# Three median-gated group-norm layers, then a two-way column convolution scan

A Trainium2 kernel in raw Bass, and a series of changes to it. Each change is traced through the code, then its result is given.

The vector and scalar engines share the per-plane means and variances of `x_sb`, with the maxima taken by the vector engine, tile by tile as the loads arrive, and leave them in `mean_var` and `stat`. For each of three layers the tensor engine averages over groups and transposes copies of the normalised statistics into `ps_values`. Five counting rounds on the scalar and vector engines then narrow a threshold, and the two middle values give the median behind a cubic, sigmoid-gated update. The scan multiplies each column state, split into `s_hi` and `s_lo`, by the weights `w_hi` and `w_lo`, first up and then down the columns, with bias and PReLU applied by the scalar and vector engines. Counting semaphores order the engines, and `link` makes the vector engine wait for its own result where the next instruction needs it.

## The inputs

The reference program's inputs, by name, type and shape:

~~~text
x: float32 [4, 1024, 32, 32]
L0_conv_cfc_w: float32 [1024, 3]
L0_conv_bn_w: float32 [1024]
L0_conv_bn_b: float32 [1024]
L1_conv_cfc_w: float32 [1024, 3]
L1_conv_bn_w: float32 [1024]
L1_conv_bn_b: float32 [1024]
L2_conv_cfc_w: float32 [1024, 3]
L2_conv_bn_w: float32 [1024]
L2_conv_bn_b: float32 [1024]
L3_conv_conv_w: float32 [1024, 1024, 1, 9]
L3_conv_conv_b: float32 [1024]
L3_conv_prelu_a: float32 []
~~~

## The kernel

This version passes the check below.

~~~python
import concourse.bass as bass
from concourse import mybir
from contextlib import ExitStack
import itertools
def gated_norm_and_column_scan_kernel(nc, x_cols, w_t, gate_params, conv_bias, prelu_slope, out_cols):
    fp32 = mybir.dt.float32
    fp32r = mybir.dt.float32r
    bf16 = mybir.dt.bfloat16
    i32 = mybir.dt.int32
    ALU = mybir.AluOpType
    ACT = mybir.ActivationFunctionType
    AX = mybir.AxisListType
    P, CT, COLS, NH = x_cols.shape
    N = 4
    H = NH // N
    C = CT * P
    PIX = H * COLS
    LAYERS = gate_params.shape[1]
    GROUP = C // 32
    NSTAT = 3
    MEDIAN_RANK = C * NSTAT // 2 - 1
    GN_EPS = 1e-5
    BN_DIV = 1.0 / (1.0 + 1e-5) ** 0.5
    HALF = C // 2
    STEPS = 2 * (COLS - 1)
    SEARCH_LO, SEARCH_WIDTH = -149 / 256, 2.0
    MARKS = P // N
    CELLS = [32, 32, 32, 32, 16]
    ROUNDS = len(CELLS)
    STEP = [SEARCH_WIDTH / 32 ** (k + 1) for k in range(ROUNDS - 1)]
    STEP.append(STEP[-1] / CELLS[-1])
    VALUES = NSTAT * CT
    SPREAD = VALUES * P
    ACT_SHARE = SPREAD // 2
    BIG = 1e30
    COPY_COL = COLS - 4
    WARM_UPS = 11
    ctx = ExitStack()
    with ctx:
        def sb(name, shape, dt=fp32):
            return ctx.enter_context(nc.sbuf_tensor(name, shape, dt))
        def pb(name, shape, dt=fp32):
            return ctx.enter_context(nc.psum_tensor(name, shape, dt))
        def sem(name):
            return ctx.enter_context(nc.semaphore(name))
        x_sb = sb("x_sb", [P, CT, COLS, NH])
        w_hi = sb("w_hi", [P, CT, C], fp32r)
        landing = ExitStack()
        w_raw = landing.enter_context(nc.sbuf_tensor("w_raw", [P, CT, C], fp32))
        landing.close()
        w_lo = sb("w_lo", [P, CT, C], fp32r)
        stage = sb("stage", [P, CT * NH])
        ident = sb("ident", [P, P])
        a_scale = sb("a_scale", [P, N, CT])
        a_shift = sb("a_shift", [P, N, CT])
        g_scale = sb("g_scale", [P, N, CT])
        g_shift = sb("g_shift", [P, N, CT])
        bias = sb("bias", [P, CT])
        neg_bias = sb("neg_bias", [P, CT])
        slope = sb("slope", [P, 1])
        neg_slope = sb("neg_slope", [P, 1])
        scratch = ExitStack()
        def tmp(name, shape, dt=fp32):
            return scratch.enter_context(nc.sbuf_tensor(name, shape, dt))
        bn_parts = tmp("bn_parts", [P, CT, N, 2, 6])
        half_max = tmp("half_max", [P, 2, N, CT])
        mean_div = tmp("mean_div", [P, N, CT])
        mean_var = tmp("mean_var", [P, N, CT, 2])
        stat = tmp("stat", [P, N, NSTAT, CT])
        unit = tmp("unit", [P, N, NSTAT, CT])
        tall = tmp("tall", [P, N, NSTAT, CT])
        cube = tmp("cube", [P, N, NSTAT + 1, CT])
        below_flags = tmp("below_flags", [P, SPREAD - ACT_SHARE], mybir.dt.uint8)
        params = tmp("params", [P, LAYERS, NSTAT + 2, CT])
        group_ones = tmp("group_ones", [P, P])
        ones_bf = tmp("ones_bf", [P, P], bf16)
        ones = tmp("ones", [P, P])
        blocks_bf = tmp("blocks_bf", [P, P], bf16)
        places = tmp("places", [P, N])
        tick = tmp("tick", [P, 1])
        thr = tmp("thr", [P, ROUNDS])
        advance = tmp("advance", [P, ROUNDS])
        base = tmp("base", [P, ROUNDS + 1])
        last_step = tmp("last_step", [P, N])
        lo_by_image = tmp("lo_by_image", [P, N])
        below = tmp("below", [P, ROUNDS])
        balance = tmp("balance", [P, ROUNDS])
        excess = tmp("excess", [P, 1])
        under = tmp("under", [P, 1], bf16)
        under_steps = tmp("under_steps", [P, 2, N], bf16)
        spread = tmp("spread", [P, 2, N, VALUES])
        tops = tmp("tops", [P, 2 * N])
        middle = tmp("middle", [2 * N, 1])
        fold = tmp("fold", [2 * N, N])
        halves = tmp("halves", [2 * N, N])
        rstd = tmp("rstd", [P, 2, N, CT])
        var = tmp("var", [P, 2, N, CT])
        t1 = tmp("t1", [P, 2, N, CT])
        t2 = tmp("t2", [P, 2, N, CT])
        gate = tmp("gate", [P, N, CT])
        grow = tmp("grow", [P, N, CT])
        pull = tmp("pull", [P, N, CT])
        scaled = tmp("scaled", [P, N, CT])
        scratch.close()
        s_hi = sb("s_hi", [P, CT, NH], fp32r)
        s_lo = sb("s_lo", [P, CT, NH], fp32r)
        act_buf = sb("act_buf", [P, HALF])
        spreading = ExitStack()
        ps_values = spreading.enter_context(nc.psum_tensor("ps_values", [P, SPREAD], fp32))
        spreading.close()
        ps_prods = pb("ps_prods", [P, 2 * HALF])
        ps_prod = [ps_prods[:, c * HALF:(c + 1) * HALF] for c in range(2)]
        ps_turns = pb("ps_turns", [P, 2 * 512])
        ps_turn = [ps_turns[:, r * 512:(r + 1) * 512] for r in range(2)]
        ps_below = pb("ps_below", [P, 2 * 512])
        ps_group = pb("ps_group", [P, 512])
        ps_means = ps_group[:, 0:N * CT]
        ps_cell = ps_group[:, 64:65]
        ps_floors = ps_group[:, 128:128 + 2 * N]
        ps_second = pb("ps_second", [P, 512])
        ps_var = ps_second[:, 0:N * CT]
        ps_mid = ps_second[:, 64:64 + P]
        ps_med = ps_second[:, 256:256 + N]
        ps_warm = ps_below[:, 0:512]
        x_loaded = [[sem(f"x_loaded{ct}_{b}") for b in range(2)] for ct in range(CT)]
        act_summed = sem("act_summed")
        act_shift_done = sem("act_shift_done")
        params_loaded = sem("params_loaded")
        folded = sem("folded")
        masks_started = sem("masks_started")
        masks_ready = sem("masks_ready")
        w_loaded = [sem(f"w_loaded{ct}") for ct in range(CT)]
        w_hi_done = sem("w_hi_done")
        w_lo_done = sem("w_lo_done")
        dve_link = sem("dve_link")
        means_asked = sem("means_asked")
        means_given = sem("means_given")
        vars_asked = sem("vars_asked")
        vars_given = sem("vars_given")
        consts_ready = sem("consts_ready")
        unit_ready = sem("unit_ready")
        dve_copied = sem("dve_copied")
        act_copied = sem("act_copied")
        pool_copied = sem("pool_copied")
        x_back = sem("x_back")
        spread_low = sem("spread_low")
        spread_high = sem("spread_high")
        thr_ready = sem("thr_ready")
        base_ready = sem("base_ready")
        lo_ready = sem("lo_ready")
        act_counted = sem("act_counted")
        below_ready = sem("below_ready")
        under_ready = sem("under_ready")
        cells_counted = sem("cells_counted")
        floors_ready = sem("floors_ready")
        tops_ready = sem("tops_ready")
        tops_turned = sem("tops_turned")
        median_ready = sem("median_ready")
        median_spread = sem("median_spread")
        logits_ready = sem("logits_ready")
        gates_ready = sem("gates_ready")
        product_done = sem("product_done")
        raw_copied = sem("raw_copied")
        transposed = sem("transposed")
        biased = sem("biased")
        negated = sem("negated")
        above_added = sem("above_added")
        column_added = sem("column_added")
        hi_written = sem("hi_written")
        state_ready = sem("state_ready")
        a_state_read = sem("a_state_read")
        norm_scaled = sem("norm_scaled")
        norm_ready = sem("norm_ready")
        x_again = sem("x_again")
        gates_folded = sem("gates_folded")
        spare_scaled = sem("spare_scaled")
        spare_ready = sem("spare_ready")
        out_scaled = sem("out_scaled")
        out_shifted = sem("out_shifted")
        out_ready = sem("out_ready")
        out_stored = sem("out_stored")
        block = ctx.enter_context(nc.Block())
        W_LOADS = 2 * CT
        MASKS = 4
        CONSTS = 4 + ROUNDS - 1
        def w_half(tile, h):
            return tile[:, h // 2, (h % 2) * HALF:(h % 2 + 1) * HALF]
        def over_rows(v, cts=CT):
            return v[:, :, :].rearrange("p n c -> p c n").unsqueeze(3).broadcast_to([P, cts, N, H])
        def column(w, ct0=0, cts=CT):
            return x_sb[:, ct0:ct0 + cts, bass.ds(w, 1), :].rearrange("p c w m -> p c (w m)")
        def by_image(col):
            return col.rearrange("p c (n h) -> p c n h", n=N)
        waste = [t[:, :].rearrange("p (w h) -> p w h", w=COLS) for t in (ps_prods, ps_turns)]
        def vector_images(ct):
            return 2 - ct % 2
        act_passes = 1 + sum(2 * (N - vector_images(ct)) for ct in range(CT))
        def copies(k, c0):
            col = x_sb[:, c0:c0 + 4, COPY_COL + k, :].rearrange("p c (n j) -> p c n j", n=N)
            each = unit[:, :, k, c0:c0 + 4].rearrange("p n c -> p c n").unsqueeze(3).broadcast_to([P, 4, N, MARKS])
            return col, each
        act_signs = stage[:, 0:ACT_SHARE // 2].bitcast(bf16)
        stage_col = stage[:, :].rearrange("p (c m) -> p c m", c=CT)
        spare_col = column(COLS - 1)
        @block.sync
        def _(sp):
            for ct in range(CT):
                for b in range(2):
                    cols = slice(b * COLS // 2, (b + 1) * COLS // 2)
                    sp.dma_start(x_sb[:, ct, cols, :], x_cols[:, ct, cols, :]).then_inc(x_loaded[ct][b], 16)
            for ct in range(CT):
                sp.dma_start(w_raw[:, ct, :], w_t[:, ct, :]).then_inc(w_loaded[ct], 16)
            sp.wait_ge(spread_high, LAYERS)
            sp.dma_start(x_sb[:, :, COPY_COL:COLS, :], x_cols[:, :, COPY_COL:COLS, :]).then_inc(x_back, 16)
            sp.wait_ge(median_spread, LAYERS)
            sp.dma_start(stage_col, x_cols[:, :, COLS - 1, :]).then_inc(x_again, 16)
            with sp.Fori(0, COLS - 2) as b:
                w = COLS - 1 - b
                sp.compute_val(w)
                sp.wait_ge(out_ready, b + 1)
                sp.dma_start(stage_col, x_cols[:, :, bass.ds(w - 1, 1), :].rearrange("p c w m -> p c (w m)"))\
                    .then_inc(x_again, 16)
                sp.dma_start(out_cols[bass.ds(w, 1)].rearrange("w p (c m) -> p c (w m)", c=CT), column(w))\
                    .then_inc(out_stored, 16)
            sp.wait_ge(out_stored, (COLS - 2) * 16)
            sp.dma_start(spare_col, x_cols[:, :, 0, :]).then_inc(x_again, 16)
            sp.wait_ge(out_ready, COLS - 1)
            sp.dma_start(out_cols[1].rearrange("p (c m) -> p c m", c=CT), column(1)).then_inc(out_stored, 16)
            for c in range(2):
                half = slice(4 * c, 4 * c + 4)
                sp.wait_ge(out_ready, COLS + c)
                sp.dma_start(out_cols[0].rearrange("p (c m) -> p c m", c=CT)[:, half, :], column(0, 4 * c, 4))\
                    .then_inc(out_stored, 16)
            sp.wait_ge(out_stored, (COLS + 1) * 16)
        @block.gpsimd
        def _(pool):
            pool.memset(ident[:, :], 0.0).then_inc(masks_started, 1)
            pool.memset(group_ones[:, :], 1.0 / GROUP).then_inc(masks_started, 1)
            pool.memset(ones_bf[:, :], 1.0).then_inc(masks_ready, 1)
            pool.memset(ones[:, :], 1.0).then_inc(masks_ready, 1)
            pool.wait_ge(masks_started, 2)
            pool.affine_select(out=ident[:, :], in_=ident[:, :], compare_op=ALU.not_equal, fill=1.0,
                               base=0, pattern=[[-1, P]], channel_multiplier=1).then_inc(masks_ready, 1)
            quads = P // GROUP
            by_group = group_ones[:, :].rearrange("p (q c) -> p q c", q=quads)
            pool.affine_select(out=by_group, in_=by_group, compare_op=ALU.is_ge, fill=0.0,
                               base=0, pattern=[[-GROUP, quads], [0, GROUP]], channel_multiplier=1)\
                .then_inc(masks_started, 1)
            pool.wait_ge(masks_started, 3)
            pool.affine_select(out=by_group, in_=by_group, compare_op=ALU.is_ge, fill=0.0,
                               base=GROUP - 1, pattern=[[GROUP, quads], [0, GROUP]], channel_multiplier=-1)\
                .then_inc(masks_ready, 1)
            pool.wait_ge(masks_ready, MASKS)
            pool.tensor_scalar(blocks_bf[:, :], group_ones[:, :], float(GROUP), 0.0, ALU.mult, ALU.add)\
                .then_inc(consts_ready, 1)
            image_of = group_ones[:, :].rearrange("p (n j) -> p n j", n=N)[:, :, 0]
            pool.tensor_scalar(last_step[:, :], image_of, GROUP * STEP[-1], 0.0, ALU.mult, ALU.add)\
                .then_inc(consts_ready, 1)
            pool.iota(places[:, :], [[-MARKS, N]], base=1, channel_multiplier=1,
                      allow_small_or_imprecise_dtypes=True).then_inc(masks_started, 1)
            pool.wait_ge(masks_started, 4)
            pool.tensor_tensor(places[:, :], places[:, :], image_of, ALU.mult).then_inc(masks_started, 1)
            pool.wait_ge(masks_started, 5)
            pool.tensor_tensor(places[:, 0:2], places[:, 0:2], places[:, 2:4], ALU.add).then_inc(masks_started, 1)
            pool.wait_ge(masks_started, 6)
            pool.tensor_tensor(places[:, 0:1], places[:, 0:1], places[:, 1:2], ALU.add).then_inc(masks_started, 1)
            pool.wait_ge(masks_started, 7)
            pool.tensor_scalar(tick[:, :], places[:, 0:1], float(GROUP), 0.0, ALU.mult, ALU.add).then_inc(masks_started, 1)
            pool.wait_ge(masks_started, 8)
            pool.tensor_scalar(thr[:, 0:1], tick[:, :], STEP[0], SEARCH_LO, ALU.mult, ALU.add)\
                .then_inc(consts_ready, 1)
            pool.tensor_scalar(base[:, 1:2], tick[:, :], STEP[1], SEARCH_LO, ALU.mult, ALU.add)\
                .then_inc(consts_ready, 1)
            for k in range(1, ROUNDS):
                step_on = STEP[k + 1] - STEP[k] if k < ROUNDS - 1 else -STEP[k]
                pool.tensor_scalar(advance[:, k:k + 1], tick[:, :], step_on, 0.0, ALU.mult, ALU.add)\
                    .then_inc(consts_ready, 1)
            pool.wait_ge(params_loaded, 48)
            pool.tensor_scalar(neg_bias[:, :], bias[:, :], -1.0, 0.0, ALU.mult, ALU.add).then_inc(folded, 1)
            pool.tensor_scalar(neg_slope[:, :], slope[:, :], -1.0, 0.0, ALU.mult, ALU.add).then_inc(folded, 1)
            for layer in range(LAYERS):
                pool.tensor_scalar(params[:, layer, NSTAT, :], params[:, layer, NSTAT, :], BN_DIV, 0.0,
                                   ALU.mult, ALU.add).then_inc(folded, 1)
                pool.wait_ge(folded, 2 * layer + 3)
                pool.tensor_tensor(params[:, layer, 0:NSTAT, :], params[:, layer, 0:NSTAT, :],
                                   params[:, layer, NSTAT, :].unsqueeze(1).broadcast_to([P, NSTAT, CT]),
                                   ALU.mult).then_inc(folded, 1)
            pool.wait_ge(consts_ready, CONSTS)
            w_halves = iter(range(W_LOADS))
            def split_low():
                for h in itertools.islice(w_halves, 1):
                    pool.wait_ge(w_hi_done, h // 2 + 1)
                    pool.tensor_tensor(w_half(w_lo, h), w_half(w_raw, h), w_half(w_hi, h).bitcast(fp32), ALU.subtract)\
                        .then_inc(w_lo_done, 1)
            for layer in range(LAYERS):
                pool.wait_ge(unit_ready, 2 * layer + 2)
                pool.tensor_copy(*copies(2, 4)).then_inc(pool_copied, 1)
                pool.wait_ge(spread_high, layer + 1)
                if layer > 0:
                    split_low()
                split_low()
                for k in range(1, ROUNDS):
                    pool.wait_ge(thr_ready, layer * (ROUNDS - 1) + k)
                    pool.tensor_tensor(base[:, k + 1:k + 2], thr[:, k:k + 1], advance[:, k:k + 1], ALU.add)\
                        .then_inc(base_ready, 1)
                    if k == ROUNDS - 1:
                        pool.wait_ge(base_ready, (layer + 1) * (ROUNDS - 1))
                        firsts = ident[:, :].rearrange("p (n j) -> p n j", n=N)[:, :, 0]
                        pool.tensor_scalar(lo_by_image[:, :], firsts, base[:, ROUNDS:ROUNDS + 1], 0.0, ALU.mult, ALU.add)\
                            .then_inc(lo_ready, 1)
                    split_low()
            pool.wait_ge(gates_folded, 1)
            pool.wait_ge(x_again, COLS * 16)
            pool.tensor_tensor(by_image(spare_col), by_image(spare_col), over_rows(a_scale), ALU.mult)\
                .then_inc(spare_scaled, 1)
            pool.wait_ge(spare_scaled, 1)
            pool.tensor_tensor(by_image(spare_col), by_image(spare_col), over_rows(a_shift), ALU.add)\
                .then_inc(spare_ready, 1)
        @block.scalar
        def _(act):
            act.dma_start(params[:, :, :, :], gate_params).then_inc(params_loaded, 16)
            act.dma_start(bias[:, :], conv_bias).then_inc(params_loaded, 16)
            act.dma_start(slope[:, :], prelu_slope.partition_broadcast(P)).then_inc(params_loaded, 16)
            act.wait_ge(masks_ready, 2)
            act.activation(ps_prods[0:2 * N, 0:1], ones[0:2 * N, 0:1], ACT.Sigmoid).then_inc(act_summed, 1)
            passes = 1
            def plane_sum(n, ct, func, out, **affine):
                nonlocal passes
                if passes >= 2:
                    act.wait_ge(act_summed, passes - 1)
                act.activation(waste[passes % 2], x_sb[:, ct, :, n * H:(n + 1) * H], func,
                               accum_out=out, **affine).then_inc(act_summed, 1)
                passes += 1
            for ct in range(CT):
                for b in range(2):
                    act.wait_ge(x_loaded[ct][b], 16)
                mine = range(vector_images(ct), N)
                for n in mine:
                    plane_sum(n, ct, ACT.Copy, mean_var[:, n, ct, 0:1], scale=1.0 / PIX)
                act.wait_ge(act_summed, passes)
                act.activation(mean_div[:, mine[0]:N, ct], mean_var[:, mine[0]:N, ct, 0], ACT.Copy,
                               scale=-PIX ** -0.5).then_inc(act_shift_done, 1)
                act.wait_ge(act_shift_done, ct + 1)
                for n in mine:
                    plane_sum(n, ct, ACT.Square, mean_var[:, n, ct, 1:2], scale=PIX ** -0.5,
                              bias=mean_div[:, n, ct:ct + 1])
            w_tiles = iter(range(CT))
            def split_high(count):
                for ct in itertools.islice(w_tiles, count):
                    act.wait_ge(w_loaded[ct], 16)
                    act.activation(w_hi[:, ct, :], w_raw[:, ct, :], ACT.Copy).then_inc(w_hi_done, 1)
            def count_signs(layer, k):
                act.activation(act_signs, ps_values[:, 0:ACT_SHARE], ACT.Sign, bias=thr[:, k:k + 1], scale=-1.0,
                               accum_out=balance[:, k:k + 1]).then_inc(act_counted, 1)
            split_high(3)
            act.wait_ge(consts_ready, CONSTS)
            for layer in range(LAYERS):
                act.wait_ge(unit_ready, 2 * layer + 1)
                for c0 in (0, 4):
                    act.activation(*copies(0, c0), ACT.Copy).then_inc(act_copied, 1)
                act.wait_ge(unit_ready, 2 * layer + 2)
                act.activation(*copies(2, 0), ACT.Copy).then_inc(act_copied, 1)
                act.wait_ge(spread_low, layer + 1)
                if layer > 0:
                    act.wait_ge(act_counted, layer * ROUNDS)
                count_signs(layer, 0)
                for k in range(1, ROUNDS):
                    act.wait_ge(thr_ready, layer * (ROUNDS - 1) + k)
                    act.wait_ge(act_counted, layer * ROUNDS + k)
                    count_signs(layer, k)
                act.wait_ge(logits_ready, layer + 1)
                act.activation(gate[:, :, :], gate[:, :, :], ACT.Sigmoid).then_inc(gates_ready, 1)
                split_high(3)
            act.wait_ge(params_loaded, 48)
            act.wait_ge(folded, 2)
            with act.Fori(0, STEPS) as i:
                for c in range(2):
                    act.wait_ge(product_done, i * 2 + (c + 1))
                    for r in range(2):
                        half = slice(r * 256, r * 256 + 256)
                        act.wait_ge(column_added, i * 4 + (2 * c + r + 3))
                        act.activation(act_buf[:, half], ps_prod[c][:, half], ACT.Copy).then_inc(raw_copied, 1)
                    for r in range(2):
                        act.wait_ge(transposed, i * 4 + (2 * c + r + 1))
                        for j in range(2):
                            ct = 4 * c + 2 * r + j
                            last = act.activation(act_buf[:, (2 * r + j) * P:(2 * r + j + 1) * P],
                                                  ps_turn[r][:, j * P:(j + 1) * P], ACT.Identity,
                                                  bias=bias[:, ct:ct + 1])
                        last.then_inc(biased, 1)
                        for j in range(2):
                            ct = 4 * c + 2 * r + j
                            last = act.activation(ps_below[:, r * 512 + j * P:r * 512 + (j + 1) * P],
                                                  ps_turn[r][:, j * P:(j + 1) * P], ACT.Relu,
                                                  bias=neg_bias[:, ct:ct + 1], scale=-1.0)
                        last.then_inc(negated, 1)
        @block.tensor
        def _(pe):
            pe.wait_ge(masks_ready, MASKS)
            pe.wait_ge(consts_ready, CONSTS)
            def keep_warm(count, bank):
                for _ in range(count):
                    pe.matmul(bank[:, :], ones_bf[:, :], ones_bf[:, :].unsqueeze(1).broadcast_to([P, 4, P]), start=True, stop=True)
            pe.wait_ge(act_summed, act_passes - 4)
            keep_warm(10, ps_warm)
            for layer in range(LAYERS + 1):
                pe.wait_ge(means_asked, layer + 1)
                pe.matmul(ps_means, group_ones[:, :], stat[:, :, 0, :], start=True, stop=True)\
                    .then_inc(means_given, 1)
                keep_warm(1, ps_warm)
                pe.wait_ge(vars_asked, layer + 1)
                pe.matmul(ps_var, group_ones[:, :], t1[:, 0, :, :].rearrange("p n c -> p (n c)"),
                          start=True, stop=True).then_inc(vars_given, 1)
                if layer == LAYERS:
                    break
                keep_warm(8, ps_warm)
                for s in range(VALUES):
                    k, c = divmod(s, CT)
                    if s == 0:
                        pe.wait_ge(act_copied, 3 * layer + 1)
                    if s == 4:
                        pe.wait_ge(act_copied, 3 * layer + 2)
                    if s == 8:
                        pe.wait_ge(dve_copied, 2 * layer + 1)
                    if s == 12:
                        pe.wait_ge(dve_copied, 2 * layer + 2)
                    if s == 16:
                        pe.wait_ge(act_copied, 3 * layer + 3)
                    if s == 20:
                        pe.wait_ge(pool_copied, layer + 1)
                    last = pe.transpose(ps_values[:, s * P:(s + 1) * P], x_sb[:, c, COPY_COL + k, :], ident[:, :])
                    if s == ACT_SHARE // P - 1:
                        last.then_inc(spread_low, 1)
                last.then_inc(spread_high, 1)
                keep_warm(3, ps_second)
                for k in range(ROUNDS - 1):
                    pe.wait_ge(under_ready, layer * (ROUNDS - 1) + k + 1)
                    pe.matmul(ps_cell, blocks_bf[:, :], under[:, :], start=True, stop=True).then_inc(cells_counted, 1)
                    if k < ROUNDS - 2:
                        keep_warm(4, ps_second)
                pe.wait_ge(lo_ready, layer + 1)
                pe.matmul(ps_floors, ones[:, :], lo_by_image[:, :].unsqueeze(1).broadcast_to([P, 2, N]),
                          start=True, stop=False)
                pe.wait_ge(below_ready, layer + 1)
                pe.matmul(ps_floors, ones_bf[:, :], under_steps[:, :, :].rearrange("p u n -> p (u n)"),
                          start=False, stop=True).then_inc(floors_ready, 1)
                pe.wait_ge(tops_ready, layer + 1)
                pe.matmul(ps_mid[0:2 * N, 0:P], tops[:, :], ident[:, :], start=True, stop=True)\
                    .then_inc(tops_turned, 1)
                pe.wait_ge(median_ready, layer + 1)
                pe.matmul(ps_med, ones[0:2 * N, :], halves[:, :], start=True, stop=True)\
                    .then_inc(median_spread, 1)
                keep_warm(4, ps_warm)
            pe.wait_ge(w_lo_done, W_LOADS)
            for _ in range(WARM_UPS):
                pe.matmul(ps_warm, w_hi[:, 0, 0:P], w_hi[:, 0, 0:HALF], start=True, stop=True)
            def unit_products(c, k, between=None):
                w_cols = slice(c * HALF, (c + 1) * HALF)
                pe.matmul(ps_prod[c], s_hi[:, k, :], w_hi[:, k, w_cols], start=(k == 0), stop=False)
                if between:
                    between()
                pe.matmul(ps_prod[c], s_hi[:, k, :], w_lo[:, k, w_cols], start=False, stop=False)
                return pe.matmul(ps_prod[c], s_lo[:, k, :], w_hi[:, k, w_cols],
                                 start=False, stop=(k == CT - 1))
            def turn(r, copies):
                pe.wait_ge(raw_copied, copies)
                for j in range(2):
                    q = 2 * r + j
                    last = pe.transpose(ps_turn[r][:, j * P:(j + 1) * P], act_buf[:, q * P:(q + 1) * P], ident[:, :])
                last.then_inc(transposed, 1)
            def scan_step(i, first):
                for k in range(4):
                    if k % 2 == 0:
                        pe.wait_ge(state_ready, i * 4 + (k // 2 + 1))
                    if k == 1 and not first:
                        unit_products(0, k, lambda: turn(0, i * 4 - 1))
                        turn(1, i * 4)
                    else:
                        unit_products(0, k)
                for k in range(2):
                    unit_products(1, k)
                for k in range(4, CT):
                    if k % 2 == 0:
                        pe.wait_ge(state_ready, i * 4 + (k // 2 + 1))
                    last = unit_products(0, k)
                last.then_inc(product_done, 1)
                unit_products(1, 2)
                unit_products(1, 3, lambda: turn(0, i * 4 + 1)).then_inc(a_state_read, 1)
                turn(1, i * 4 + 2)
                for k in range(4, CT):
                    last = unit_products(1, k)
                last.then_inc(product_done, 1)
            scan_step(0, True)
            scan_step(1, False)
            with pe.Fori(2, STEPS, 2) as i:
                scan_step(i, False)
                scan_step(i + 1, False)
            for r in range(2):
                turn(r, 4 * STEPS - 1 + r)
        @block.vector
        def _(dve):
            links = [0]
            def link(ins):
                links[0] += 1
                ins.then_inc(dve_link, 1)
                dve.wait_ge(dve_link, links[0])
            def rsqrt(out, a, u, v):
                link(dve.tensor_scalar(out.bitcast(i32), a.bitcast(i32), -0.5, float(0x5F3759DF), ALU.mult, ALU.add))
                for _ in range(3):
                    link(dve.tensor_tensor(u, out, out, ALU.mult))
                    link(dve.scalar_tensor_tensor(v, u, -0.5, a, ALU.mult, ALU.mult))
                    link(dve.scalar_tensor_tensor(out, v, 1.5, out, ALU.add, ALU.mult))
            group_var, plane_var = var[:, 0, :, :], var[:, 1, :, :]
            group_rstd, plane_rstd = rstd[:, 0, :, :], rstd[:, 1, :, :]
            for ct in range(CT):
                for b in range(2):
                    dve.wait_ge(x_loaded[ct][b], 16)
                    cols = slice(b * COLS // 2, (b + 1) * COLS // 2)
                    for n in range(vector_images(ct)):
                        last = dve.bn_stats(bn_parts[:, ct, n, b, :], x_sb[:, ct, cols, n * H:(n + 1) * H])
                    if b == 1:
                        link(last)
                        for n in range(vector_images(ct)):
                            dve.bn_aggr(mean_var[:, n, ct, :], bn_parts[:, ct, n, :, :].rearrange("p b s -> p (b s)"))
                    last = dve.tensor_reduce(half_max[:, b, :, ct],
                                             x_sb[:, ct, cols, :].rearrange("p w (n h) -> p n w h", n=N),
                                             AX.XY, ALU.max)
            link(last)
            dve.tensor_tensor(stat[:, :, 1, :], half_max[:, 0, :, :], half_max[:, 1, :, :], ALU.max)
            dve.wait_ge(act_summed, act_passes)
            dve.tensor_copy(stat[:, :, 0, :], mean_var[:, :, :, 0]).then_inc(means_asked, 1)
            dve.tensor_scalar(plane_var, mean_var[:, :, :, 1], PIX / (PIX - 1.0), 1e-30, ALU.mult, ALU.max)
            dve.memset(a_scale[:, :, :], 1.0)
            link(dve.memset(a_shift[:, :, :], 0.0))
            dve.wait_ge(masks_ready, MASKS)
            dve.wait_ge(consts_ready, CONSTS)
            dve.wait_ge(params_loaded, 48)
            dve.wait_ge(folded, 2 * LAYERS + 2)
            dve.tensor_tensor(fold[:, :], ident[0:2 * N, 0:N], ident[0:2 * N, N:2 * N], ALU.add)
            def group_norm(layer):
                if layer > 0:
                    dve.tensor_tensor(plane_var, stat[:, :, 2, :], stat[:, :, 2, :], ALU.mult)
                dve.wait_ge(means_given, layer + 1)
                means = ps_means.rearrange("p (n c) -> p n c", n=N)
                link(dve.tensor_tensor(unit[:, :, 0:2, :], stat[:, :, 0:2, :],
                                       means.unsqueeze(2).broadcast_to([P, N, 2, CT]), ALU.subtract))
                link(dve.tensor_tensor(t2[:, 0, :, :], unit[:, :, 0, :], unit[:, :, 0, :], ALU.mult))
                dve.scalar_tensor_tensor(t1[:, 0, :, :], plane_var, (PIX - 1.0) / PIX, t2[:, 0, :, :],
                                         ALU.mult, ALU.add).then_inc(vars_asked, 1)
                if layer > 0:
                    link(dve.tensor_tensor(pull[:, :, :], pull[:, :, :], grow[:, :, :], ALU.mult))
                    dve.tensor_tensor(a_scale[:, :, :], a_scale[:, :, :], scaled[:, :, :], ALU.add)
                    link(dve.tensor_tensor(a_shift[:, :, :], a_shift[:, :, :], pull[:, :, :], ALU.add))
                link(dve.tensor_tensor(pull[:, :, :], a_shift[:, :, :], means, ALU.subtract))
                dve.wait_ge(vars_given, layer + 1)
                link(dve.tensor_scalar(group_var.rearrange("p n c -> p (n c)"), ps_var,
                                       GN_EPS, None, ALU.add))
                if layer > 0:
                    rsqrt(group_rstd, group_var, t1[:, 0, :, :], t2[:, 0, :, :])
                else:
                    both = "p a n c -> p (a n c)"
                    rsqrt(*(t[:, :, :, :].rearrange(both) for t in (rstd, var, t1, t2)))
                    link(dve.tensor_tensor(stat[:, :, 2, :], plane_var, plane_rstd, ALU.mult))
            def median(layer):
                values = unit[:, :, :, :].rearrange("p n k c -> p n (k c)")
                dve.wait_ge(spread_high, layer + 1)
                for k in range(ROUNDS):
                    if k > 0:
                        dve.wait_ge(thr_ready, layer * (ROUNDS - 1) + k)
                    link(dve.tensor_scalar(below_flags[:, :], ps_values[:, ACT_SHARE:SPREAD], thr[:, k:k + 1],
                                           ACT_SHARE / 2 - MEDIAN_RANK - 0.25, ALU.is_lt, ALU.add,
                                           accum_out=below[:, k:k + 1]))
                    dve.wait_ge(act_counted, layer * ROUNDS + k + 1)
                    if k < ROUNDS - 1:
                        dve.scalar_tensor_tensor(under[:, :], below[:, k:k + 1], -2.0, balance[:, k:k + 1],
                                                 ALU.mult, ALU.is_ge).then_inc(under_ready, 1)
                        if k > 0:
                            dve.wait_ge(base_ready, layer * (ROUNDS - 1) + k)
                        dve.wait_ge(cells_counted, layer * (ROUNDS - 1) + k + 1)
                        dve.scalar_tensor_tensor(thr[:, k + 1:k + 2], ps_cell, STEP[k], base[:, k + 1:k + 2],
                                                 ALU.mult, ALU.add).then_inc(thr_ready, 1)
                last = ROUNDS - 1
                link(dve.scalar_tensor_tensor(excess[:, :], balance[:, last:last + 1], 0.5, below[:, last:last + 1],
                                              ALU.mult, ALU.add))
                for upper in range(2):
                    ins = dve.scalar_tensor_tensor(under_steps[:, upper, :], excess[:, :].broadcast_to([P, N]),
                                                   float(upper), last_step[:, :], ALU.is_le, ALU.mult)
                ins.then_inc(below_ready, 1)
                dve.wait_ge(floors_ready, layer + 1)
                floors = ps_floors.rearrange("p (u n) -> p u n", u=2)
                each = values.unsqueeze(1).broadcast_to([P, 2, N, VALUES])
                link(dve.tensor_tensor(spread[:, :, :, :], each,
                                       floors.unsqueeze(3).broadcast_to([P, 2, N, VALUES]), ALU.is_lt))
                link(dve.scalar_tensor_tensor(spread[:, :, :, :], spread[:, :, :, :], -BIG, each,
                                              ALU.mult, ALU.subtract))
                dve.tensor_reduce(tops[:, :].rearrange("p (u n) -> p u n", u=2), spread[:, :, :, :], AX.X, ALU.max)\
                    .then_inc(tops_ready, 1)
                dve.wait_ge(tops_turned, layer + 1)
                link(dve.tensor_reduce(middle[:, :], ps_mid[0:2 * N, 0:P], AX.X, ALU.max))
                dve.tensor_scalar(halves[:, :], fold[:, :], middle[:, 0:1], -0.5, ALU.mult, ALU.mult)\
                    .then_inc(median_ready, 1)
                dve.wait_ge(median_spread, layer + 1)
            for layer in range(LAYERS):
                dve.tensor_copy(cube[:, :, NSTAT, :],
                                params[:, layer, NSTAT + 1, :].unsqueeze(1).broadcast_to([P, N, CT]))
                group_norm(layer)
                dve.tensor_tensor(unit[:, :, 0:2, :], unit[:, :, 0:2, :],
                                  group_rstd.unsqueeze(2).broadcast_to([P, N, 2, CT]), ALU.mult).then_inc(unit_ready, 1)
                dve.tensor_tensor(unit[:, :, 2, :], stat[:, :, 2, :], group_rstd, ALU.mult).then_inc(unit_ready, 1)
                dve.wait_ge(unit_ready, 2 * layer + 1)
                for c0 in (0, 4):
                    dve.tensor_copy(*copies(1, c0)).then_inc(dve_copied, 1)
                median(layer)
                link(dve.tensor_tensor(tall[:, :, :, :].rearrange("p n k c -> p n (k c)"),
                                       unit[:, :, :, :].rearrange("p n k c -> p n (k c)"),
                                       ps_med.unsqueeze(2).broadcast_to([P, N, VALUES]), ALU.subtract))
                dve.tensor_tensor(cube[:, :, 0:NSTAT, :], tall[:, :, :, :], tall[:, :, :, :], ALU.mult)
                weights = params[:, layer, 0:NSTAT, :].unsqueeze(1).broadcast_to([P, N, NSTAT, CT])
                link(dve.tensor_tensor(tall[:, :, :, :], tall[:, :, :, :], weights, ALU.mult))
                link(dve.tensor_tensor(cube[:, :, 0:NSTAT, :], cube[:, :, 0:NSTAT, :], tall[:, :, :, :], ALU.mult))
                dve.tensor_reduce(gate[:, :, :], cube[:, :, :, :].rearrange("p n k c -> p n c k"), AX.X, ALU.add)\
                    .then_inc(logits_ready, 1)
                dve.wait_ge(gates_ready, layer + 1)
                link(dve.tensor_tensor(tall[:, :, :, :], unit[:, :, :, :],
                                       gate[:, :, :].unsqueeze(2).broadcast_to([P, N, NSTAT, CT]), ALU.mult))
                dve.tensor_tensor(stat[:, :, :, :], stat[:, :, :, :], tall[:, :, :, :], ALU.add)\
                    .then_inc(means_asked, 1)
                link(dve.tensor_tensor(grow[:, :, :], gate[:, :, :], group_rstd, ALU.mult))
                dve.tensor_tensor(scaled[:, :, :], a_scale[:, :, :], grow[:, :, :], ALU.mult)
            group_norm(LAYERS)
            dve.tensor_tensor(g_scale[:, :, :], a_scale[:, :, :], group_rstd, ALU.mult).then_inc(gates_folded, 1)
            link(dve.tensor_tensor(g_shift[:, :, :], pull[:, :, :], group_rstd, ALU.mult))
            def norm_column(w, count):
                dve.tensor_tensor(by_image(column(w)), by_image(column(w)), over_rows(g_scale), ALU.mult)\
                    .then_inc(norm_scaled, 1)
                dve.wait_ge(norm_scaled, count + 1)
                dve.tensor_tensor(by_image(column(w)), by_image(column(w)), over_rows(g_shift), ALU.add)\
                    .then_inc(norm_ready, 1)
            def state_high(w, ct0, nth):
                dve.wait_ge(column_added, nth)
                dve.tensor_scalar(s_hi[:, ct0:ct0 + 2, :], column(w, ct0, 2), 1.0, None, ALU.mult)\
                    .then_inc(hi_written, 1)
            def state_low(w, ct0, nth):
                dve.wait_ge(hi_written, nth)
                dve.tensor_tensor(s_lo[:, ct0:ct0 + 2, :], column(w, ct0, 2),
                                  s_hi[:, ct0:ct0 + 2, :].bitcast(fp32), ALU.subtract).then_inc(state_ready, 1)
            def scan_step(i, w, last=False):
                for c in range(2):
                    def add_above(r):
                        y = act_buf[:, r * 256:(r + 1) * 256].rearrange("p (c m) -> p c m", c=2)
                        col = column(w, 4 * c + 2 * r, 2)
                        dve.wait_ge(biased, i * 4 + (2 * c + r + 1))
                        dve.scalar_tensor_tensor(col, y, 0.0, col, ALU.max, ALU.add).then_inc(above_added, 1)
                    def add_below(r):
                        below = ps_below[:, r * 512:r * 512 + 256].rearrange("p (c m) -> p c m", c=2)
                        col = column(w, 4 * c + 2 * r, 2)
                        dve.wait_ge(above_added, i * 4 + (2 * c + r + 1))
                        dve.wait_ge(negated, i * 4 + (2 * c + r + 1))
                        dve.scalar_tensor_tensor(col, below, neg_slope[:, 0:1], col, ALU.mult, ALU.add)\
                            .then_inc(column_added, 1)
                    nth = i * 4 + (2 * c + 5)
                    add_above(0)
                    add_below(0)
                    add_above(1)
                    if not last:
                        if c == 0:
                            dve.wait_ge(a_state_read, i + 1)
                        state_high(w, 4 * c, nth)
                        state_low(w, 4 * c, nth)
                    add_below(1)
                    if not last:
                        state_high(w, 4 * c + 2, nth + 1)
                        state_low(w, 4 * c + 2, nth + 1)
                    else:
                        half = slice(4 * c, 4 * c + 4)
                        col = column(w, 4 * c, 4)
                        dve.wait_ge(column_added, nth + 1)
                        dve.wait_ge(spare_ready, 1)
                        dve.tensor_tensor(col, col, spare_col[:, half, :], ALU.add).then_inc(out_ready, 1)
            def gated_column(nth):
                dve.wait_ge(x_again, nth * 16)
                dve.tensor_tensor(by_image(stage_col), by_image(stage_col), over_rows(a_scale), ALU.mult)\
                    .then_inc(out_scaled, 1)
                dve.wait_ge(out_scaled, nth)
                dve.tensor_tensor(by_image(stage_col), by_image(stage_col), over_rows(a_shift), ALU.add)\
                    .then_inc(out_shifted, 1)
            def output_column(w, nth, pairs):
                dve.wait_ge(state_ready, pairs)
                dve.wait_ge(out_shifted, nth)
                dve.tensor_tensor(column(w), column(w), stage_col, ALU.add).then_inc(out_ready, 1)
            for q in range(4):
                pair = by_image(column(0, 2 * q, 2))
                scale, shift = (v[:, :, 2 * q:2 * q + 2].rearrange("p n c -> p c n").unsqueeze(3)
                                .broadcast_to([P, 2, N, H]) for v in (g_scale, g_shift))
                link(dve.tensor_tensor(pair, pair, scale, ALU.mult))
                dve.tensor_tensor(pair, pair, shift, ALU.add).then_inc(column_added, 1)
                state_high(0, 2 * q, q + 1)
                state_low(0, 2 * q, q + 1)
            dve.wait_ge(x_back, 16)
            norm_column(1, 0)
            with dve.Fori(0, COLS - 2) as i:
                dve.wait_ge(norm_ready, i + 1)
                scan_step(i, i + 1)
                norm_column(i + 2, i + 1)
            dve.wait_ge(norm_ready, COLS - 1)
            scan_step(COLS - 2, COLS - 1)
            gated_column(1)
            output_column(COLS - 1, 1, 4 * COLS)
            with dve.Fori(0, COLS - 2) as b:
                w = COLS - 2 - b
                dve.compute_val(w)
                scan_step(b + (COLS - 1), w)
                gated_column(b + 2)
                output_column(w, b + 2, (b + COLS) * 4 + 4)
            scan_step(STEPS - 1, 0, last=True)
def kernel(x, L0_conv_cfc_w, L0_conv_bn_w, L0_conv_bn_b, L1_conv_cfc_w, L1_conv_bn_w, L1_conv_bn_b,
           L2_conv_cfc_w, L2_conv_bn_w, L2_conv_bn_b, L3_conv_conv_w, L3_conv_conv_b, L3_conv_prelu_a):
    import numpy as np
    import concourse.bacc as bacc
    from concourse.bass_utils import run_bass_kernel_spmd
    x = np.asarray(x)
    n, c, h, w = x.shape
    p, ct = 128, c // 128
    x_cols = np.ascontiguousarray(x.reshape(n, ct, p, h, w).transpose(2, 1, 4, 0, 3)).reshape(p, ct, w, n * h)
    w_t = np.ascontiguousarray(np.asarray(L3_conv_conv_w)[:, :, 0, 4].T.reshape(ct, p, c).transpose(1, 0, 2))
    by_tile = lambda v: np.asarray(v).reshape(ct, p, -1).transpose(1, 2, 0)
    gates = np.ascontiguousarray(np.stack([
        np.concatenate([by_tile(a), by_tile(b), by_tile(d)], axis=1)
        for a, b, d in ((L0_conv_cfc_w, L0_conv_bn_w, L0_conv_bn_b),
                        (L1_conv_cfc_w, L1_conv_bn_w, L1_conv_bn_b),
                        (L2_conv_cfc_w, L2_conv_bn_w, L2_conv_bn_b))], axis=1))
    bias = np.ascontiguousarray(by_tile(L3_conv_conv_b)[:, 0, :])
    slope = np.asarray(L3_conv_prelu_a).reshape(1)
    nc = bacc.Bacc("TRN2", target_bir_lowering=False, num_devices=1)
    arrays = {"x_cols": x_cols, "w_t": w_t, "gates": gates, "conv_bias": bias, "prelu_slope": slope}
    args = [nc.dram_tensor(name, a.shape, mybir.dt.from_np(a.dtype), kind="ExternalInput").ap()
            for name, a in arrays.items()]
    out = nc.dram_tensor("out_cols", (w, p, ct * n * h), mybir.dt.float32, kind="ExternalOutput").ap()
    gated_norm_and_column_scan_kernel(nc, *args, out)
    got = run_bass_kernel_spmd(nc, [arrays], core_ids=[0]).results[0]["out_cols"]
    return np.ascontiguousarray(got.reshape(w, p, ct, n, h).transpose(3, 2, 1, 4, 0)).reshape(n, c, h, w)
~~~

## The check

Each version is built for the chip and then run in the instruction-level simulator with its race detector on. The run must end, and the outputs must be finite and agree with the reference within bounds. A version can fail by a data race (a PSUM bank conflict among them), a semaphore race, a deadlock, NaN or inf, wrong values, a read of memory that it has not written, or a refusal by the build. The simulator fills memory that was never written with NaN and refuses most reads of bytes that still belong to an earlier tile.

## Change 1, to the kernel above

~~~diff
--- before.py
+++ after.py
@@ -436,21 +436,22 @@
                 for k in range(ROUNDS - 1):
                     pe.wait_ge(under_ready, layer * (ROUNDS - 1) + k + 1)
                     pe.matmul(ps_cell, blocks_bf[:, :], under[:, :], start=True, stop=True).then_inc(cells_counted, 1)
-                    if k < ROUNDS - 2:
-                        keep_warm(4, ps_second)
+                    keep_warm(4, ps_second)
                 pe.wait_ge(lo_ready, layer + 1)
                 pe.matmul(ps_floors, ones[:, :], lo_by_image[:, :].unsqueeze(1).broadcast_to([P, 2, N]),
                           start=True, stop=False)
                 pe.wait_ge(below_ready, layer + 1)
                 pe.matmul(ps_floors, ones_bf[:, :], under_steps[:, :, :].rearrange("p u n -> p (u n)"),
                           start=False, stop=True).then_inc(floors_ready, 1)
+                keep_warm(4, ps_warm)
                 pe.wait_ge(tops_ready, layer + 1)
                 pe.matmul(ps_mid[0:2 * N, 0:P], tops[:, :], ident[:, :], start=True, stop=True)\
                     .then_inc(tops_turned, 1)
+                keep_warm(1, ps_warm)
                 pe.wait_ge(median_ready, layer + 1)
-                pe.matmul(ps_med, ones[0:2 * N, :], halves[:, :], start=True, stop=True)\
+                pe.matmul(ps_med, middle[:, 0:1].broadcast_to([2 * N, P]), fold[:, :], start=True, stop=True)\
                     .then_inc(median_spread, 1)
-                keep_warm(4, ps_warm)
+                keep_warm(8, ps_warm)
             pe.wait_ge(w_lo_done, W_LOADS)
             for _ in range(WARM_UPS):
                 pe.matmul(ps_warm, w_hi[:, 0, 0:P], w_hi[:, 0, 0:HALF], start=True, stop=True)
~~~

The change adds `keep_warm` matmuls around the median's steps on the tensor engine and computes `ps_med` from a broadcast `middle` and `fold` instead of from `ones` and `halves`. Two things are to be checked: whether the added matmuls into `ps_second` and `ps_warm` overwrite only values no longer needed, and whether `ps_med` still holds the value and scale that the vector engine subtracts from `unit`.

`keep_warm` overwrites all 512 columns of its bank. The extra four on `ps_second` follow the last `ps_cell` matmul, which lies in `ps_group`. `ps_var` was read by a linked `tensor_scalar` before the vector engine raised `under_ready`, and this layer's `ps_mid` and `ps_med` are written afterwards. `ps_warm` shares its bank with columns 2048 to 2559 of `ps_values`, and the new calls there come after `below_ready`, when the vector engine's five counts are done. The added matmuls destroy nothing live.

`tops` is the maximum of `spread * -BIG - each`, so `middle` holds each middle value negated, one row for the lower and one for the upper of each image. `halves` is `fold * middle * -0.5`, and the product with `ones` summed its two rows per image into the median. The new product sums `middle` through `fold` directly and never uses `halves`, so the factor -0.5 is gone. `ps_med` holds minus twice the median. `tall` becomes `unit` plus twice the median, and every cube, logit and gate built on it is wrong.

Verdict: it gives wrong values.

Result: the version gave wrong values.

~~~text
output 0 (4, 1024, 32, 32): relative error 3.500e-01 (under 2e-2 is asked for); farthest at (3, 382, 30, 10): -24.77203369140625 for -10.479531288146973
~~~

## Change 2, to the kernel above

~~~diff
--- before.py
+++ after.py
@@ -133,6 +133,8 @@
         w_hi_done = sem("w_hi_done")
         w_lo_done = sem("w_lo_done")
         dve_link = sem("dve_link")
+        max_taken = sem("max_taken")
+        halves_taken = sem("halves_taken")
         means_asked = sem("means_asked")
         means_given = sem("means_given")
         vars_asked = sem("vars_asked")
@@ -199,6 +201,7 @@
             col = x_sb[:, c0:c0 + 4, COPY_COL + k, :].rearrange("p c (n j) -> p c n j", n=N)
             each = unit[:, :, k, c0:c0 + 4].rearrange("p n c -> p c n").unsqueeze(3).broadcast_to([P, 4, N, MARKS])
             return col, each
+        junk = stage[:, :].rearrange("p (w h) -> p w h", w=COLS)
         act_signs = stage[:, 0:ACT_SHARE // 2].bitcast(bf16)
         stage_col = stage[:, :].rearrange("p (c m) -> p c m", c=CT)
         spare_col = column(COLS - 1)
@@ -522,11 +525,11 @@
                         link(last)
                         for n in range(vector_images(ct)):
                             dve.bn_aggr(mean_var[:, n, ct, :], bn_parts[:, ct, n, :, :].rearrange("p b s -> p (b s)"))
-                    last = dve.tensor_reduce(half_max[:, b, :, ct],
-                                             x_sb[:, ct, cols, :].rearrange("p w (n h) -> p n w h", n=N),
-                                             AX.XY, ALU.max)
+                    if b == 1:
+                        for n in range(N):
+                            last = dve.tensor_scalar(junk, x_sb[:, ct, :, n * H:(n + 1) * H], 1.0, -3e38,
+                                                     ALU.mult, ALU.max, accum_out=stat[:, n, 1, ct:ct + 1])
             link(last)
-            dve.tensor_tensor(stat[:, :, 1, :], half_max[:, 0, :, :], half_max[:, 1, :, :], ALU.max)
             dve.wait_ge(act_summed, act_passes)
             dve.tensor_copy(stat[:, :, 0, :], mean_var[:, :, :, 0]).then_inc(means_asked, 1)
             dve.tensor_scalar(plane_var, mean_var[:, :, :, 1], PIX / (PIX - 1.0), 1e-30, ALU.mult, ALU.max)
~~~

The change replaces the two half-plane `tensor_reduce` maxima and their combination by one `tensor_scalar` per image, which writes its elementwise result to `junk` and its maximum to `stat`. Two things are to be checked: whether `accum_out` leaves the whole-plane maximum in `stat[:, n, 1, ct:ct + 1]`, and whether successive writes of `junk` are ordered as the race detector requires.

Each `tensor_scalar` reads `x_sb[:, ct, :, n * H:(n + 1) * H]`, 32 by 32 elements, which is the whole plane of one image. It multiplies by 1.0 and reduces with `ALU.max` from -3e38, the form in which the kernel's count into `below` reduces with `ALU.add`. It runs under `b == 1`, after both halves of the tile have been awaited. Each `stat[:, n, 1, ct:ct + 1]` receives its plane's maximum.

`junk` views all 1024 columns of `stage`, so the four `tensor_scalar` of a tile write the same bytes. On tile 0 the vector engine issues four `bn_stats`, waits on `dve_link` for the fourth, issues two `bn_aggr`, and then writes `junk` for n = 0 without an increment. The write for n = 1 follows with no wait between. The vector engine has confirmed its instructions through the fourth, while the earlier write is its seventh.

The second write of `junk` is therefore unordered with the first, and the race detector refuses it. `junk` is a discarded output, so on a chip no value would suffer; the check's rule alone is broken.

Verdict: it fails with a data race.

Result: the version failed with a data race.

~~~text
RaceCondition: Single-core race (core 0)
WRITE(stage) without proper synchronization with prior op WRITE(stage) which is DVE instruction #7, but this WRITE is only synchronized with DVE instructions through #4.
Prior Instruction I-1075 : DVE TensorScalarPtr out=[dt.float32@stage_set:[[1024, 128], [1, 1024]], dt.float32@stat_set+8:[[96, 128], [1, 1]]] in=[dt.float32@x_sb_set:[[32768, 128], [128, 32], [1, 32]], 1, -300000000000000000000000000000000000000] op0=AluOpType.mult reverse0=False op1=AluOpType.max reverse1=False apply_transpose=False is_tensor_scalar_addr=False is_scalar_tensor_tensor=False is_tensor_tensor_scan=False negate_second_output=False 
[cut]
~~~

## Change 3, to the kernel above

~~~diff
--- before.py
+++ after.py
@@ -63,7 +63,6 @@
         def tmp(name, shape, dt=fp32):
             return scratch.enter_context(nc.sbuf_tensor(name, shape, dt))
         bn_parts = tmp("bn_parts", [P, CT, N, 2, 6])
-        half_max = tmp("half_max", [P, 2, N, CT])
         mean_div = tmp("mean_div", [P, N, CT])
         mean_var = tmp("mean_var", [P, N, CT, 2])
         stat = tmp("stat", [P, N, NSTAT, CT])
@@ -133,6 +132,8 @@
         w_hi_done = sem("w_hi_done")
         w_lo_done = sem("w_lo_done")
         dve_link = sem("dve_link")
+        max_taken = sem("max_taken")
+        halves_taken = sem("halves_taken")
         means_asked = sem("means_asked")
         means_given = sem("means_given")
         vars_asked = sem("vars_asked")
@@ -199,6 +200,7 @@
             col = x_sb[:, c0:c0 + 4, COPY_COL + k, :].rearrange("p c (n j) -> p c n j", n=N)
             each = unit[:, :, k, c0:c0 + 4].rearrange("p n c -> p c n").unsqueeze(3).broadcast_to([P, 4, N, MARKS])
             return col, each
+        discard = [stage[:, b * 512:(b + 1) * 512].bitcast(bf16).rearrange("p (w h) -> p w h", w=COLS) for b in range(2)]
         act_signs = stage[:, 0:ACT_SHARE // 2].bitcast(bf16)
         stage_col = stage[:, :].rearrange("p (c m) -> p c m", c=CT)
         spare_col = column(COLS - 1)
@@ -452,8 +454,12 @@
                     .then_inc(median_spread, 1)
                 keep_warm(4, ps_warm)
             pe.wait_ge(w_lo_done, W_LOADS)
-            for _ in range(WARM_UPS):
+            for _ in range(WARM_UPS - 3):
                 pe.matmul(ps_warm, w_hi[:, 0, 0:P], w_hi[:, 0, 0:HALF], start=True, stop=True)
+            pe.matmul(ps_warm, w_hi[:, 0, 0:P], w_hi[:, 0:4, 0:P], start=True, stop=True)
+            pe.matmul(ps_warm, w_hi[:, 0, 0:P], w_hi[:, 0, 0:P].unsqueeze(1).broadcast_to([P, 4, P]), start=True, stop=True)
+            pe.matmul(ps_warm, w_hi[:, 0, 0:P], w_hi[:, 0, 0:8].unsqueeze(1).broadcast_to([P, 64, 8]), start=True, stop=True)
+            pe.matmul(ps_warm, w_hi[:, 0, 0:P], w_hi[:, 0, 1:HALF + 1], start=True, stop=True)
             def unit_products(c, k, between=None):
                 w_cols = slice(c * HALF, (c + 1) * HALF)
                 pe.matmul(ps_prod[c], s_hi[:, k, :], w_hi[:, k, w_cols], start=(k == 0), stop=False)
@@ -512,21 +518,27 @@
                     link(dve.scalar_tensor_tensor(out, v, 1.5, out, ALU.add, ALU.mult))
             group_var, plane_var = var[:, 0, :, :], var[:, 1, :, :]
             group_rstd, plane_rstd = rstd[:, 0, :, :], rstd[:, 1, :, :]
+            bn_halves = 0
             for ct in range(CT):
                 for b in range(2):
                     dve.wait_ge(x_loaded[ct][b], 16)
                     cols = slice(b * COLS // 2, (b + 1) * COLS // 2)
                     for n in range(vector_images(ct)):
-                        last = dve.bn_stats(bn_parts[:, ct, n, b, :], x_sb[:, ct, cols, n * H:(n + 1) * H])
+                        dve.bn_stats(bn_parts[:, ct, n, b, :], x_sb[:, ct, cols, n * H:(n + 1) * H])\
+                            .then_inc(halves_taken, 1)
+                        bn_halves += 1
                     if b == 1:
-                        link(last)
+                        dve.wait_ge(halves_taken, bn_halves)
                         for n in range(vector_images(ct)):
                             dve.bn_aggr(mean_var[:, n, ct, :], bn_parts[:, ct, n, :, :].rearrange("p b s -> p (b s)"))
-                    last = dve.tensor_reduce(half_max[:, b, :, ct],
-                                             x_sb[:, ct, cols, :].rearrange("p w (n h) -> p n w h", n=N),
-                                             AX.XY, ALU.max)
-            link(last)
-            dve.tensor_tensor(stat[:, :, 1, :], half_max[:, 0, :, :], half_max[:, 1, :, :], ALU.max)
+                        for n in range(N):
+                            taken = N * ct + n
+                            if taken >= 2:
+                                dve.wait_ge(max_taken, taken - 1)
+                            dve.tensor_scalar(discard[n % 2], x_sb[:, ct, :, n * H:(n + 1) * H], 1.0, -3e38,
+                                              ALU.mult, ALU.max, accum_out=stat[:, n, 1, ct:ct + 1])\
+                                .then_inc(max_taken, 1)
+            dve.wait_ge(max_taken, N * CT)
             dve.wait_ge(act_summed, act_passes)
             dve.tensor_copy(stat[:, :, 0, :], mean_var[:, :, :, 0]).then_inc(means_asked, 1)
             dve.tensor_scalar(plane_var, mean_var[:, :, :, 1], PIX / (PIX - 1.0), 1e-30, ALU.mult, ALU.max)
~~~

The change takes plane maxima with `tensor_scalar` and `accum_out` through two alternating `discard` buffers, drops `half_max`, counts `bn_stats` on `halves_taken`, and replaces three of the warm-up matmuls by four with other moving operands. Two things are to be checked: whether each `discard` buffer's previous write is complete, by `max_taken`, before its next one, and whether the `halves_taken` wait covers every `bn_parts` entry that `bn_aggr` reads.

Each `discard` entry is 512 fp32 columns of `stage` viewed as 1024 bf16 elements, one 32 by 32 plane, and the two do not overlap. Write number `taken = N * ct + n` uses entry `n % 2`, so with N = 4 that entry's previous write is number `taken - 2`. The wait for `max_taken` at `taken - 1` counts numbers 0 to `taken - 2`. Every rewrite follows the completion it needs.

Even tiles issue 4 `bn_stats` and odd tiles 2, 24 in all. `bn_halves` is the running total and is awaited before `bn_aggr` reads both halves of its `bn_parts` entry, so all of them are covered.

Behind each tile's `bn_aggr` come four `tensor_scalar`, and `max_taken` at 32 is awaited before `tensor_copy`. That wait counts increments of vector instructions issued behind every `bn_aggr`, so the vector engine's `mean_var` entries and all 32 maxima are ready; the wait on `act_summed` still covers the scalar engine's. The four new moving operands have 512 columns each, fill `ps_warm` exactly, and lie in `w_hi` tiles finished before `w_lo_done` reached 16.

Verdict: it passes the check.

Result: the version passed the check.
